# A change to a kernel

A Trainium2 kernel in raw Bass. Each change is traced through the code before it is run; then its result is given, and at the end why.

## The inputs

From the reference program:

~~~python
kernel_name = 'mk_decoder_postln_d1_seqx_r8_32a30b'
~~~

The reference program's inputs, by name, type and shape:

~~~text
x: float32 [16, 64, 256]
ctx_2048: float32 [16, 64, 256]
L0_attn_Wq: float32 [256, 1536]
L0_attn_Wk: float32 [256, 1536]
L0_attn_Wv: float32 [256, 384]
L0_attn_Wb: float32 [256, 12]
L0_attn_Wa: float32 [256, 12]
L0_attn_Wg: float32 [256, 384]
L0_attn_Wo: float32 [384, 256]
L0_attn_conv_wq: float32 [1536, 4]
L0_attn_conv_wk: float32 [1536, 4]
L0_attn_conv_wv: float32 [384, 4]
L0_attn_A_log: float32 [12]
L0_attn_dt_bias: float32 [12]
L0_attn_norm_w: float32 [32]
L0_xattn_ln_w: float32 [256]
L0_xattn_ln_b: float32 [256]
L0_xattn_wq: float32 [2048, 256]
L0_xattn_wq_scale: float32 []
L0_xattn_q_in_scale: float32 [256]
L0_xattn_wqx: float32 [2048, 256]
L0_xattn_wqx_scale: float32 []
L0_xattn_qx_in_scale: float32 [256]
L0_xattn_wk: float32 [1024, 256]
L0_xattn_wk_scale: float32 []
L0_xattn_k_in_scale: float32 [256]
L0_xattn_wv: float32 [1024, 256]
L0_xattn_wv_scale: float32 []
L0_xattn_v_in_scale: float32 [256]
L0_xattn_w_kv_x: float32 [2048, 256]
L0_xattn_qln_w: float32 [128]
L0_xattn_qln_b: float32 [128]
L0_xattn_kln_w: float32 [128]
L0_xattn_kln_b: float32 [128]
L0_xattn_qxln_w: float32 [128]
L0_xattn_qxln_b: float32 [128]
L0_xattn_kxln_w: float32 [128]
L0_xattn_kxln_b: float32 [128]
L0_xattn_wproj: float32 [256, 4096]
L0_xattn_proj_w_scale: float32 []
L0_xattn_proj_in_scale: float32 []
L0_xattn_proj_smooth: float32 [4096]
L0_ffn_gate_w: float32 [8, 256]
L0_ffn_expert_fc1: float32 [8, 176, 256]
L0_ffn_expert_fc2: float32 [8, 176, 256]
L0_ffn_expert_proj: float32 [8, 256, 176]
L0_ffn_shared_fc1: float32 [704, 256]
L0_ffn_shared_fc2: float32 [704, 256]
L0_ffn_shared_proj: float32 [256, 704]
L0_ffn_shared_gate_w: float32 [1, 256]
~~~

## The kernel

This version passes the check below. Parts that the changes do not touch are left out, as marked.

~~~python
from contextlib import ExitStack
from itertools import chain
import numpy as np
import concourse.bass as bass
from concourse import mybir
F32 = mybir.dt.float32
F16 = mybir.dt.float16
BF16 = mybir.dt.bfloat16
U16 = mybir.dt.uint16
U32 = mybir.dt.uint32
ALU = mybir.AluOpType
ACT = mybir.ActivationFunctionType
AX = mybir.AxisListType
P = 128
T = 64
D = 256
KT = D // P
NTOK = 1024
NT = NTOK // P
H = 12
DV = 32
HV = H * DV
NPAIR = H // 2
CH1 = 24 + 2 * H * P + 2 * HV
WS = 64.0
BLK = 32
NBLK = P // BLK
# ... lines 28 to 33 stand in the diff
    def value(self, per, k=0):
        base = self.off * per + k
        return base if self.reg is None else self.reg * (self.stride * per) + base
    def before(self, n=1):
# ... lines 38 to 44 left out
class Signal:
    def __init__(self, sem, per):
        self.sem, self.per = sem, per
    def wait(self, eng, t, k):
        if t.exists:
            eng.wait_ge(self.sem, t.value(self.per, k))
    def count(self, eng, t, k):
        if t.reg is None:
            return t.value(self.per, k)
        reg = eng.alloc_register(f"count_{eng.bass.next_id()}")
        eng.reg_mov(reg, t.value(self.per, k))
        return eng.snap(reg, min_val=0)
class Chain:
    def __init__(self, eng, sem):
        self.eng, self.sem, self.n = eng, sem, 0
# ... lines 60 to 63 left out
class TileChain:
    def __init__(self, eng, sem):
        self.eng, self.sem, self.per, self.n, self.t = eng, sem, 0, 0, None
# ... lines 67 to 74 left out
    def wait(self, n=None):
        self.eng.wait_ge(self.sem, self.t.value(self.per, self.n if n is None else n))
# ... lines 77 to 79 left out
def over(ap, axis, shape):
    return ap.unsqueeze(axis).broadcast_to(shape)
# ... lines 82 to 91 left out
def weave(*programs):
    programs = list(programs)
    while programs:
# ... lines 95 to 101 stand in the diff
        def pb(name):
            return ctx.enter_context(nc.psum_tensor(name, [P, 512], F32))
        def sem(name):
# ... lines 105 to 116 stand in the diff
        cw = sb("cw", [27, 4])
        consts = sb("consts", [2 * P + 3 * T])
# ... lines 119 to 175 left out
        NW = 4
        wcut = [0, 24 + 512 * 1, 24 + 512 * 3, 24 + 512 * 5, CH1]
        s_w = [sem(f"w1_loaded{i}") for i in range(NW)]
        s_xh, s_xl, s_wh, s_wl = sem("xh_done"), sem("xl_done"), sem("wh_done"), sem("wl_done")
# ... lines 180 to 186 left out
        gg_ready, gg_done = sig("gg_ready", 1), sig("gg_done", 1)
        tap_done, conv_done, summed, silu_done = sig("tap_done", 7), sig("conv_done", 7), sig("conv_summed", 7), sig("silu_done", 7)
# ... lines 189 to 203 left out
        with nc.Block() as block:
            @block.sync
            def _(sp):
                sp.dma_start(xT32[:], io["xT"].rearrange("(k p) n -> p k n", p=P)).then_inc(s_x, 16)
                w1 = io["w1"].rearrange("(k p) n -> p k n", p=P)
                for i in range(NW):
                    sp.dma_start(w32[:, :, wcut[i]:wcut[i + 1]], w1[:, :, wcut[i]:wcut[i + 1]]).then_inc(s_w[i], 16)
                    if i == 0:
                        sp.dma_start(consts[:], io["consts"]).then_inc(s_c, 16)
                        for dst, src in ((eyes[:].rearrange("p a b -> p (a b)"), "eyes"), (cw[:], "convw"), (dtb[:], "dtb"),
                                         (alog[:], "alog"), (normw[:], "normw")):
# ... lines 215 to 221 stand in the diff
                    scaled, ue_read, stored, y_before, y_now, xf_before, yd_now, sol_before = (
                        (s.sem, s.count(sp, n, k)) if n.exists else None for s, n, k in waits)
                    sp.wait_ge(*scaled)
                    if b4.exists:
                        sp.wait_ge(*ue_read)
                    for b in range(NBLK):
                        c = b * BLK
                        sp.dma_start(UD[b].rearrange("h s t -> s h t"),
                                     UP[c:c + BLK, t.parity, :, 0, c:c + BLK]).then_inc(ud_stored.sem, 16)
                    sp.wait_ge(*stored)
                    if b4.exists:
                        sp.wait_ge(*y_before)
# ... lines 234 to 245 stand in the diff
                    else:
                        sp.wait_ge(s_zero, 3)
                    for b in range(NBLK):
                        c = b * BLK
# ... lines 250 to 256 stand in the diff
                yd_stored.wait(sp, Tile(NT - 1), 32)
                xf_loaded.wait(sp, Tile(NT - 1), 16 * NBLK)
            @block.tensor
            def _(pe):
# ... lines 261 to 266 left out
                pe.wait_ge(s_wh, 1)
                pe.wait_ge(s_wl, 1)
# ... lines 269 to 392 left out
            def _(act):
# ... lines 394 to 413 left out
                def taps(t, u):
                    proj_ready.wait(act, t, u + 1)
                    (silu_done.wait(act, t, u - 1) if u >= 2 else silu_done.wait(act, t.before(), 7))
                    for dst, tap in ((acc, 0), (far, 3)):
                        for c in range(4 if u < 6 else 3):
                            i = act.activation(dst[:, u % 2, c, :], proj[u % 2][:, c * P:(c + 1) * P], ACT.Copy,
                                               scale=cw[:, 4 * u + c, 3 - tap:4 - tap])
                    i.then_inc(tap_done.sem, 1)
                def silu(t, u):
                    summed.wait(act, t, u + 1)
                    if u < 6:
                        (gram_ready.wait(act, t, u - 1) if u >= 2 else gram_ready.wait(act, t.before(), 5 + u))
                        (sq_done.wait(act, t, u - 1) if u >= 2 else sq_done.wait(act, t.before(), 5 + u))
                        act.activation(kq[:, u % 2].rearrange("p a b n -> p (a b n)"),
                                       acc[:, u % 2].rearrange("p c n -> p (c n)"), ACT.Silu,
                                       scale=1 / WS).then_inc(silu_done.sem, 1)
                    else:
                        vt_ready.wait(act, t.before(), 1)
                        act.activation(vT[:], acc[:, u % 2, 0:3, :], ACT.Silu, scale=1 / WS).then_inc(silu_done.sem, 1)
# ... lines 433 to 436 left out
                def gate(t):
# ... lines 438 to 447 stand in the diff
                            else:
                                gate(t)
                        if tf is not None and u == 4:
                            onT_ready.wait(act, tf, 1)
                            wo_ready.wait(act, tf.before(), 1)
                            act.activation(onh[:].rearrange("p c n -> p (c n)"), turn[:, 0:HV], ACT.Copy).then_inc(onh_done.sem, 1)
# ... lines 454 to 457 left out
                        if tf is not None and u == 1:
# ... lines 459 to 464 stand in the diff
                ch = Chain(pool, pch)
                pool.memset(ones[:], 1.0)
                pool.memset(epsc[:], EPS)
                ch(pool.memset(mhalf[:], -0.5))
# ... lines 469 to 479 left out
                def scale_u(tb):
                    gram_used.wait(pool, tb, 6)
                    bp_done.wait(pool, tb, 1)
                    summed.wait(pool, tb, 7)
# ... lines 484 to 510 left out
                def deviation(tf):
                    mv_done.wait(pool, tf, 1)
                    ec(pool.tensor_tensor(rs[:], mv[:, 1:2], epsc[:, 0:1], ALU.add))
                    pool.tensor_tensor(rs[:], rs[:], mhalf[:, 0:1], ALU.pow).then_inc(rs_done.sem, 1)
                def front(t, tb, tf):
# ... lines 516 to 527 stand in the diff
                        if t is not None:
                            summed.wait(pool, t, 4)
# ... lines 530 to 535 stand in the diff
                        gate_w(tb)
                    if t is not None:
                        sum_taps(t, 5)
# ... lines 539 to 544 stand in the diff
                        r = slice(b * T, (b + 1) * T)
                        pool.tensor_tensor(UP[r, tb.parity, :, 0, r], UP[r, tb.parity, :, 0, r],
                                           over(offblk[r, :], 1, [T, H, T]), ALU.mult).then_inc(u_masked.sem, 1)
                    u_masked.wait(pool, tb, 2)
                def gate_w(tb):
                    gg_done.wait(pool, tb, 1)
                    v = gs[:, tb.parity].rearrange("p (h d) -> p h d", h=H)
                    pool.tensor_tensor(v, v, over(normw[:], 1, [P, H, DV]), ALU.mult).then_inc(gsn_done.sem, 1)
                woven_tiles(pool, front)
            @block.vector
            def _(v):
                ch = Chain(v, dch)
                v.wait_ge(s_xh, 1)
                v.tensor_tensor(xl[:], xT32[:], xh[:], ALU.subtract).then_inc(s_xl, 1)
                def w_low(i):
                    v.wait_ge(s_wh, i + 1)
# ... lines 561 to 681 left out
                def end(t, part):
# ... lines 683 to 696 left out
                    elif part == 3:
                        onh_done.wait(v, t, 1)
                        wo_ready.wait(v, t.before(), 1)
                        v.tensor_tensor(onl[:].rearrange("p c n -> p (c n)"), turn[:, 0:HV],
                                        onh[:].rearrange("p c n -> p (c n)"), ALU.subtract).then_inc(onl_done.sem, 1)
                    elif part == 4:
                        wo_ready.wait(v, t, 1)
                        v.scalar_tensor_tensor(y[:], sol[1][:, 0:D], 1 / WS, xt, ALU.mult, ALU.add).then_inc(res_done.sem, 1)
# ... lines 705 to 708 left out
                    else:
                        rs_done.wait(v, t, 1)
                        v.tensor_scalar(xt, y[:], mv[:, 0:1], rs[:, 0:1], ALU.subtract, ALU.mult).then_inc(x1_done.sem, 1)
                def ending(tf, part):
# ... lines 713 to 718 stand in the diff
                    early_ends = {5: 3, 6: 4}
                    if t is not None:
                        cc.start(t)
# ... lines 722 to 738 stand in the diff
                            end(tf, early_ends[u])
# ... lines 740 to 748 left out
                        if t is not None and u == 6:
# ... lines 750 to 760 stand in the diff
    ahead(Tile(0))
    def whole(n):
        t = n // UN
        unit(Tile(n - 1) if n else None, Tile(n), Tile(n + 1) if n + 1 < UN * NT else None,
# ... lines 765 to 767 left out
    with eng.Fori(0, NT - 3) as i:
        for u in range(2 * UN, 3 * UN):
            unit(Tile(u - 1, i, UN), Tile(u, i, UN), Tile(u + 1, i, UN), Tile(1, i, 1) if u % UN == 1 else None)
    for n in range(UN * (NT - 1), UN * NT):
        whole(n)
    unit(Tile(UN * NT - 1), None, None, None)
# ... lines 774 to 780 stand in the diff
        def pb(name):
            return ctx.enter_context(nc.psum_tensor(name, [P, 512], F32))
        def sem(name):
# ... lines 784 to 801 stand in the diff
        rinsc = sb("rinsc", [8])
# ... lines 803 to 828 left out
        y = sb("y2", [D])
# ... lines 830 to 840 stand in the diff
        dch, pch = sem("dve_setup2"), sem("pool_setup2")
# ... lines 842 to 852 left out
        def turned(c):
# ... lines 854 to 867 stand in the diff
                if n is not None and n.reg is None:
                    step(n.off)
                unit(l, n, m, te)
            return both
# ... lines 872 to 899 stand in the diff
                for t in range(NT):
                    pe.wait_ge(s_xn, t + 1)
                    if t >= 2:
                        pe.wait_ge(s_ln, t - 1)
                    for k in range(KT):
                        i = pe.transpose(pj[t % 2][:, k * P:(k + 1) * P], xn[:, t, k * P:(k + 1) * P], ident[:])
                    i.then_inc(s_xT, 1)
                def chunk(n, c):
                    u = n.off % UN
                    if c == 0:
                        v_used.wait(pe, n.before(), 1)
                    elif c == 3:
# ... lines 912 to 919 stand in the diff
                    if is_self(u):
                        s = (0, 0, 2, 3)[c]
                        terms = [(xq[:, bass.ds(tile, 1), s, k, :].rearrange("p a n -> p (a n)"), w[:, u, c, k, :])
                                 for k in range(KT) for w in (w2h, w2l)]
# ... lines 924 to 936 left out
                def turn(n, c):
# ... lines 938 to 941 left out
                    for j in range(4):
                        dst = bank[:, j * P:(j + 1) * P]
                        if c < 2:
                            dst = bank[:, j // 2 * D:(j // 2 + 1) * D].rearrange("p (b h s) -> p h b s", b=2, h=2)[:, j % 2]
# ... lines 946 to 975 left out
                def project(te, l):
# ... lines 977 to 983 stand in the diff
                def ahead(n):
                    for c in range(4):
                        chunk(n, c)
# ... lines 987 to 1006 left out
                        scores(m)
# ... lines 1008 to 1056 stand in the diff
                    for h in range(4):
                        i = act.activation(sq[:, c, h], pj[c][:, h * P:(h + 1) * P], ACT.Square, scale=P ** -0.5,
                                           accum_out=ms[:, c, h:h + 1])
                    i.then_inc(ms_done.sem, 1)
                def affine(n, c):
# ... lines 1062 to 1065 left out
                    if c == 2:
                        dst = kT[:, n.parity].rearrange("p g n -> p (g n)")
                    else:
                        dst = qT[:, n.parity, 2 * c:2 * c + 2].rearrange("p g b h s -> p (g b h s)")
                    act.activation(dst, turned(c)[:], ACT.Identity, bias=lnp[:, 2 * j + 1:2 * j + 2],
                                   scale=lnp[:, 2 * j:2 * j + 1]).then_inc(tq_used.sem, 1)
# ... lines 1072 to 1081 left out
                def unit(l, n, m, te):
# ... lines 1083 to 1094 left out
                    if n is not None:
                        pt_ready.wait(act, n, 1)
                        pv_ready.wait(act, n.before(), 1)
                        act.activation(PT[:], ptb[:], ACT.Copy).then_inc(pt_used.sem, 1)
                skewed_units(act, ahead, with_setup(step, unit))
            @block.gpsimd
            def _(pool):
                ch = Chain(pool, pch)
                ch(pool.memset(mhalf[:], -0.5))
                pool.wait_ge(s_c2, 1)
                for t in range(NT):
                    pool.wait_ge(s_mv, t + 1)
                    ch(pool.tensor_scalar(rs[:, t], mv[:, t, 1:2], EPS, 1.0, ALU.add, ALU.mult))
                    pool.tensor_tensor(rs[:, t], rs[:, t], mhalf[:, 0:1], ALU.pow).then_inc(s_rs, 1)
                def by_input(t):
                    pool.wait_ge(s_ln, t + 1)
# ... lines 1111 to 1129 stand in the diff
                    j = (0 if is_self(n.off % UN) else 1) + (2 if c == 2 else 0)
                    pc(pool.tensor_tensor(rq[:, c], ms[:, c], epsw[:, j:j + 1].broadcast_to([P, 4]), ALU.add))
# ... lines 1132 to 1137 left out
                def unit(l, n, m, te):
# ... lines 1139 to 1143 left out
                    if n is not None:
                        rc_done.wait(pool, n, 1)
                        v = sc[:, n.parity].rearrange("p (g t) -> p g t", t=T)
                        pool.tensor_tensor(v, v, over(rc[:], 2, [P, 8, T]), ALU.mult).then_inc(p_done.sem, 1)
                    if te is not None:
                        tc.start(te)
                        mv_done.wait(pool, te, 1)
                        tc(pool.tensor_tensor(rs[:, 0], mv[:, 0, 1:2], spare[:], ALU.add))
                        pool.tensor_tensor(rs[:, 0], rs[:, 0], mhalf[:, 0:1], ALU.pow).then_inc(rs_done.sem, 1)
                skewed_units(pool, ahead, with_setup(step, unit))
# ... lines 1154 to 1160 stand in the diff
                ch(v.reciprocal(rsm[:], smooth))
                v.tensor_scalar(rsm[:, 16:], rsm[:, 16:], 1 / WS, None, ALU.mult)
# ... lines 1163 to 1166 left out
                v.memset(epsw[:, 3:4], EPS * WS * WS).then_inc(s_c2, 1)
                def quantise(yv, mg, last):
# ... lines 1169 to 1172 left out
                    ch2(v.tensor_tensor(yv, yv, mg, ALU.add))
                    v.tensor_tensor(yv, yv, mg, ALU.subtract).then_inc(last["sem"], 1)
# ... lines 1175 to 1208 stand in the diff
                    ch(v.bn_stats(st[:, t], X[:, t, :]))
                    v.bn_aggr(mv[:, t], st[:, t]).then_inc(s_mv, 1)
                for t in range(NT):
# ... lines 1212 to 1218 stand in the diff
                    tq_ready.wait(v, n.before(), c + 1)
                    v.tensor_tensor(qn[:, c].rearrange("p (h d) -> p h d", d=P), pj[c][:].rearrange("p (h d) -> p h d", d=P),
                                    over(rq[:, c], 2, [P, 4, P]), ALU.mult).then_inc(qn_done.sem, 1)
# ... lines 1222 to 1224 left out
                def spread(n):
# ... lines 1226 to 1230 left out
                    v.tensor_tensor(sc[:, n.parity].rearrange("p (g t) -> p g t", t=T), s3, over(mx[:], 2, [P, 8, T]),
                                    ALU.subtract).then_inc(sub_done.sem, 1)
# ... lines 1233 to 1250 left out
                def unit(l, n, m, te):
# ... lines 1252 to 1260 left out
                    if te is not None:
# ... lines 1262 to 1264 left out
                        v.scalar_tensor_tensor(y[:], ptb[:, 0:D], pscale[:, 0:1], xt, ALU.mult, ALU.add).then_inc(yt_done.sem, 1)
# ... lines 1266 to 1271 left out
                    if te is not None:
# ... lines 1273 to 1282 stand in the diff
NC3 = 6
# ... lines 1284 to 1295 left out
def stage3(nc, io, X, out):
    with ExitStack() as ctx:
        def sb(name, shape, dt=F32):
            return ctx.enter_context(nc.sbuf_tensor(name, [P] + shape, dt))
        def pb(name):
            return ctx.enter_context(nc.psum_tensor(name, [P, 512], F32))
        def sem(name):
            return ctx.enter_context(nc.semaphore(name))
        def sig(name, per):
            return Signal(sem(name), per)
        NSLOT = 4
        raw = sb("raw3", [NSLOT, 2 * 2 * FC])
# ... lines 1308 to 1316 left out
        xh = sb("x3h", [KT, NTOK], F16)
        xl = sb("x3l", [KT, NTOK], F16)
# ... lines 1319 to 1343 left out
        s_id, s_wr = sem("ident3_loaded"), sem("wr_loaded")
        NU = NC3 + NG3
        s_raw = [sem(f"raw3_loaded{i}") for i in range(NSLOT)]
        s_hi, s_lo, s_wrh, s_wrl = sem("w3_hi"), sem("w3_lo"), sem("wr_hi"), sem("wr_lo")
# ... lines 1348 to 1356 left out
        def raw_here(eng, n):
            eng.wait_ge(s_raw[n % NSLOT], 16 * (n // NSLOT + 1))
# ... lines 1359 to 1361 left out
        with nc.Block() as block:
# ... lines 1363 to 1460 left out
                def cut(n):
                    raw_here(act, n)
                    if n < NC3:
                        dst, src = wuh[:, n].rearrange("p k n -> p (k n)"), raw[:, n % NSLOT, 0:4 * FC]
                    else:
                        b = 4 * (n - NC3)
                        m = min(4, NB3 - b)
                        dst, src = wdh[:, b:b + m].rearrange("p n c -> p (n c)"), raw[:, n % NSLOT, 0:m * D]
                    act.activation(dst, src, ACT.Copy, scale=WS).then_inc(s_hi, 1)
# ... lines 1470 to 1485 left out
                def high(t, g):
                    t_ready.wait(act, t, g + 1)
                    two_before(act, down_done, t, g, NG3)
                    q, n = (t.parity + g) % 2, min(4, NB3 - 4 * g) * P
                    act.activation(hTh[:, q, 0:n], tb_[q][:, 0:n], ACT.Copy).then_inc(hi_done.sem, 1)
# ... lines 1491 to 1512 left out
            def _(v):
# ... lines 1514 to 1516 left out
                def cut(n):
                    v.wait_ge(s_hi, n + 1)
                    if n < NC3:
                        c = slice(0, 4 * FC)
                        hi, lo = (w[:, n].rearrange("p k n -> p (k n)") for w in (wuh, wul))
                    else:
                        b = 4 * (n - NC3)
                        m = min(4, NB3 - b)
                        c = slice(0, m * D)
                        hi, lo = (w[:, b:b + m].rearrange("p n c -> p (n c)") for w in (wdh, wdl))
                    v.scalar_tensor_tensor(lo, raw[:, n % NSLOT, c], WS, hi, ALU.mult, ALU.subtract).then_inc(s_lo, 1)
# ... lines 1528 to 1576 left out
                def low(t, g):
                    hi_done.wait(v, t, g + 1)
                    two_before(v, down_done, t, g, NG3)
                    q, n = (t.parity + g) % 2, min(4, NB3 - 4 * g) * P
                    v.tensor_tensor(hTl[:, q, 0:n], tb_[q][:, 0:n], hTh[:, q, 0:n], ALU.subtract).then_inc(lo_done.sem, 1)
                def finish(t):
# ... lines 1583 to 1585 left out
                    v.scalar_tensor_tensor(y[:], yb[t.parity][:, 0:D], 1 / WS, xt, ALU.mult, ALU.add).then_inc(yt_done.sem, 1)
# ... lines 1587 to 1602 left out
                skewed_tiles(v, front)
# ... lines 1604 to 1611 stand in the diff
    from concourse.bass_utils import run_bass_kernel_spmd as run
    A = {k: np.asarray(v) for k, v in inputs.items()}
    L = lambda n: A["L0_attn_" + n]
    rows = lambda a: np.ascontiguousarray(np.broadcast_to(a.reshape(1, -1), (P, a.size)))
    cuts = lambda a: [a[:, h * P:(h + 1) * P] for h in range(H)]
    q, k = cuts(L("Wq")), cuts(L("Wk"))
    cq, ck = [c.reshape(H, P, 4) for c in (L("conv_wq"), L("conv_wk"))]
    w1 = [L("Wb"), L("Wa")]
# ... lines 1620 to 1638 left out
    Y = lambda n: A["L0_xattn_" + n]
    wqT, wqxT, wkT, wvT, wkvxT = (Y(n).T for n in ("wq", "wqx", "wk", "wv", "w_kv_x"))
    w2 = []
    for q_, k_, v_ in ((wqT, wkT, wvT), (wqxT, wkvxT[:, :G * P], wkvxT[:, G * P:])):
        for half in range(2):
# ... lines 1644 to 1646 left out
    prm2 = [cols(Y("ln_w"), 2), cols(Y("ln_b"), 2)]
# ... lines 1648 to 1664 left out
    feed, io = {}, {}
# ... lines 1666 to 1668 left out
        io[n] = nc.dram_tensor("in_" + n, a.shape, F32, kind="ExternalInput").ap()
# ... lines 1670 to 1673 left out
~~~

## The check

Each version is built for the chip and then run in the instruction-level simulator with its race detector on. The run must end, and the outputs must be finite and agree with the reference within bounds. A version can fail by a data race, a semaphore race, a deadlock, NaN or inf, wrong values, a read of memory that it has not written, or a refusal by the build. The simulator fills memory that was never written with NaN and refuses most reads of bytes that still belong to an earlier tile.

## Change 1, to the kernel above

~~~diff
--- before.py
+++ after.py
@@ -28,6 +28,10 @@
 YP = NBLK * H
 SOLVE = 4
 EPS = 1e-5
+G = 8
+UN = 4
+CH2 = 4 * 512
+EARLY = UN * 4
 class Tile:
     def __init__(self, off, reg=None, stride=2):
         self.off, self.reg, self.stride = off, reg, stride
@@ -95,7 +99,109 @@
         for p in list(programs):
             if next(p, "end") == "end":
                 programs.remove(p)
-def stage1(nc, io, X):
+class WeightCut:
+    NSLOT = 4
+    def __init__(self, nc, ctx, io):
+        def sb(name, shape):
+            return ctx.enter_context(nc.sbuf_tensor(name, [P] + shape, F32))
+        def sem(name):
+            return ctx.enter_context(nc.semaphore(name))
+        self.io = io
+        chunk = KT * 512
+        halves = UN * 4 * chunk // 2
+        self.region = sb("region", [self.NSLOT * chunk + 2 * halves])
+        at = self.NSLOT * chunk
+        self.raw = self.region[:, 0:at].rearrange("p (s k n) -> p s k n", k=KT, n=512)
+        self.w2h, self.w2l = (
+            self.region[:, at + i * halves:at + (i + 1) * halves].bitcast(F16).rearrange(
+                "p (u c k n) -> p u c k n", u=UN, c=4, k=KT) for i in range(2))
+        self.wmean = sb("wmean", [self.NSLOT, 8])
+        self.prm = sb("prm", [12 + 8 + 6 + 32])
+        self.insc = self.prm[:, 4:12]
+        self.order = [("w", u, c) for u in range(UN) for c in range(4)] + [("ctx", k, 0) for k in range(2)] + \
+                     [("wp", k, 0) for k in range(8)]
+        self.prm_loaded = sem("prm_loaded")
+        self.loaded = [sem(f"raw_loaded{i}") for i in range(self.NSLOT)]
+        self.scaled, self.summed, self.mean_done = sem("w_scaled"), sem("w_summed"), sem("w_mean")
+        self.centered, self.high_done, self.low_done = sem("w_centered"), sem("w_hi"), sem("w_lo")
+    def chunks(self, what, *units):
+        return [n for n, k in enumerate(self.order) if k[0] == what and (k[1] in units or not units)]
+    def slot(self, n):
+        return self.raw[:, n % self.NSLOT]
+    def is_scaled(self, n):
+        what, u, c = self.order[n]
+        return what == "w" and (u < UN // 2 or c < 2)
+    def is_centered(self, n):
+        what, u, c = self.order[n]
+        return what == "w" and c < 3
+    def count(self, kind, n):
+        return sum(kind(m) for m in range(n + 1))
+    def scale_of(self, n):
+        return WS if self.order[n][0] == "w" and not self.is_scaled(n) else 1.0
+    def wait_loaded(self, eng, n):
+        eng.wait_ge(self.loaded[n % self.NSLOT], 16 * (n // self.NSLOT + 1))
+    def load(self, sp, n):
+        what, a, b = self.order[n]
+        if n >= self.NSLOT:
+            last = self.order[n - self.NSLOT][0]
+            sp.wait_ge(self.high_done if last == "wp" else self.low_done, n - self.NSLOT + 1)
+        dst = self.slot(n)
+        if what == "w":
+            src = self.io["w2"].rearrange("(k p) n -> p k n", p=P)[:, :, a * CH2 + b * 512:a * CH2 + (b + 1) * 512]
+        elif what == "ctx":
+            src = self.io["ctxT"].rearrange("(k p) n -> p k n", p=P)[:, :, a * 512:(a + 1) * 512]
+        else:
+            src = self.io["wproj"].rearrange("(n p) c -> p n c", p=P)[:, a * 4:(a + 1) * 4, :]
+            dst = dst.rearrange("p k n -> p (k n)").rearrange("p (n c) -> p n c", c=D)
+        sp.dma_start(dst, src).then_inc(self.loaded[n % self.NSLOT], 16)
+    def by_input(self, act, n):
+        self.wait_loaded(act, n)
+        if self.is_scaled(n):
+            _, u, c = self.order[n]
+            s = ((0, 0, 2, 3) if u < UN // 2 else (1, 1))[c]
+            for k in range(KT):
+                i = act.activation(self.slot(n)[:, k, :], self.slot(n)[:, k, :], ACT.Copy,
+                                   scale=self.insc[:, 2 * s + k:2 * s + k + 1])
+            i.then_inc(self.scaled, 1)
+    def mean(self, v, n):
+        if not self.is_centered(n):
+            return
+        if self.is_scaled(n):
+            v.wait_ge(self.scaled, self.count(self.is_scaled, n))
+        else:
+            self.wait_loaded(v, n)
+        means = self.wmean[:, n % self.NSLOT]
+        v.tensor_reduce(means, self.slot(n).rearrange("p k (h d) -> p (k h) d", d=P), AX.X, ALU.add).then_inc(self.summed, 1)
+        v.wait_ge(self.summed, self.count(self.is_centered, n))
+        v.tensor_scalar(means, means, -1.0 / P, None, ALU.mult).then_inc(self.mean_done, 1)
+    def center(self, pool, n):
+        if self.is_centered(n):
+            heads = self.slot(n).rearrange("p k (h d) -> p (k h) d", d=P)
+            pool.wait_ge(self.mean_done, self.count(self.is_centered, n))
+            pool.tensor_tensor(heads, heads, over(self.wmean[:, n % self.NSLOT], 2, [P, 8, P]), ALU.add).then_inc(self.centered, 1)
+    def high(self, act, n, dst):
+        src = self.slot(n)
+        if self.order[n][0] == "wp":
+            src = src.rearrange("p k n -> p (k n)")
+        if self.is_scaled(n):
+            act.wait_ge(self.scaled, self.count(self.is_scaled, n))
+        if self.is_centered(n):
+            act.wait_ge(self.centered, self.count(self.is_centered, n))
+        act.activation(dst, src, ACT.Copy, scale=self.scale_of(n)).then_inc(self.high_done, 1)
+    def low(self, v, n, high, dst):
+        v.wait_ge(self.high_done, n + 1)
+        v.scalar_tensor_tensor(dst, self.slot(n), self.scale_of(n), high, ALU.mult, ALU.subtract).then_inc(self.low_done, 1)
+    def act_step(self, act, n):
+        if n + 1 < EARLY:
+            self.by_input(act, n + 1)
+        _, u, c = self.order[n]
+        self.high(act, n, self.w2h[:, u, c])
+    def dve_step(self, v, n):
+        if n + 1 < EARLY:
+            self.mean(v, n + 1)
+        _, u, c = self.order[n]
+        self.low(v, n, self.w2h[:, u, c], self.w2l[:, u, c])
+def stage1(nc, io, X, cut):
     with ExitStack() as ctx:
         def sb(name, shape, dt=F32):
             return ctx.enter_context(nc.sbuf_tensor(name, [P] + shape, dt))
@@ -105,12 +211,16 @@
             return ctx.enter_context(nc.semaphore(name))
         def sig(name, per):
             return Signal(sem(name), per)
-        xT32 = sb("xT32", [KT, NTOK])
-        xh = sb("xh", [KT, NTOK], F16)
-        xl = sb("xl", [KT, NTOK], F16)
-        w32 = sb("w32", [KT, CH1])
-        wh = sb("wh", [KT, CH1], F16)
-        wl = sb("wl", [KT, CH1], F16)
+        def part(start, words):
+            return cut.region[:, start:start + words], start + words
+        w32, at = part(0, KT * CH1)
+        xT32, at = part(at, KT * NTOK)
+        wh, at = part(at, KT * CH1 // 2)
+        wl, at = part(at, KT * CH1 // 2)
+        xh, at = part(at, KT * NTOK // 2)
+        xl, at = part(at, KT * NTOK // 2)
+        w32, xT32 = (a.rearrange("p (k n) -> p k n", k=KT) for a in (w32, xT32))
+        wh, wl, xh, xl = (a.bitcast(F16).rearrange("p (k n) -> p k n", k=KT) for a in (wh, wl, xh, xl))
         wo32 = sb("wo32", [3, D])
         woh = sb("woh", [3, D], F16)
         wol = sb("wol", [3, D], F16)
@@ -215,7 +325,8 @@
                             sp.dma_start(dst, io[src]).then_inc(s_c, 16)
                 sp.dma_start(X[:], io["x"].rearrange("(t p) d -> p t d", p=P)).then_inc(s_X, 16)
                 sp.dma_start(wo32[:], io["wo"].rearrange("(k p) n -> p k n", p=P)).then_inc(s_wo, 16)
-                def back(t):
+                sp.dma_start(cut.prm[:], io["prm2"]).then_inc(cut.prm_loaded, 16)
+                def back(t, while_eliminated=(), while_stored=()):
                     b4 = t.before()
                     waits = [(u_scaled, t, 2), (ue_loaded, b4, 32), (ud_stored, t, 16 * NBLK), (y_done, b4, 1),
                              (y_done, t, 1), (xf_loaded, b4, 16 * NBLK), (yd_stored, t, 32), (sol_ready, b4, SOLVE - 1)]
@@ -234,12 +345,16 @@
                     for odd in range(2):
                         sp.dma_start(Ue[odd * YP:(odd + 1) * YP].rearrange("p s t -> p (s t)"),
                                      UD.rearrange("b h s t -> (b h) (s t)")).then_inc(ue_loaded.sem, 16)
+                    for n in while_eliminated:
+                        cut.load(sp, n)
                     sp.wait_ge(*y_now)
                     if b4.exists:
                         sp.wait_ge(*xf_before)
                     for odd in range(2):
                         sp.dma_start(YD.rearrange("b h (s a) t -> a (b h) s t", a=2)[odd],
                                      Yn[odd * YP:(odd + 1) * YP]).then_inc(yd_stored.sem, 16)
+                    for n in while_stored:
+                        cut.load(sp, n)
                     sp.wait_ge(*yd_now)
                     if b4.exists:
                         sp.wait_ge(*sol_before)
@@ -250,7 +365,16 @@
                         sp.dma_start(Xf[c:c + BLK, :, c:c + BLK],
                                      YD[b].rearrange("h s t -> s h t")).then_inc(xf_loaded.sem, 16)
                 def front(t, tb, tf):
-                    if tb is not None:
+                    if t is not None and t.reg is None and t.off == NT - 1:
+                        sp.wait_ge(s_wh, NW + 1)
+                        sp.wait_ge(s_wl, NW + 1)
+                        for n in range(cut.NSLOT):
+                            cut.load(sp, n)
+                    if tb is not None and t is None:
+                        back(tb, range(cut.NSLOT, 7), range(7, 8))
+                        for n in range(8, EARLY):
+                            cut.load(sp, n)
+                    elif tb is not None:
                         back(tb)
                 woven_tiles(sp, front)
                 ud_stored.wait(sp, Tile(NT - 1), 16 * NBLK)
@@ -438,10 +562,20 @@
                     gg_ready.wait(act, t, 1)
                     on_done.wait(act, t.before(2), 1)
                     act.activation(gs[:, t.parity, :], proj[1][:, 0:HV], ACT.Silu, scale=1 / WS).then_inc(gg_done.sem, 1)
+                def cut_steps(t, tb, point):
+                    if t is None:
+                        early = {0: (0, 3), 4: (3, 4), 7: (4, 7)} if tb is not None else {0: (7, 13), 4: (13, 14), 7: (14, 16)}
+                        for n in range(*early.get(point, (0, 0))):
+                            cut.act_step(act, n)
                 def front(t, tb, tf):
                     if t is not None:
                         taps(t, 0)
+                    if t is None and tb is not None:
+                        act.wait_ge(cut.prm_loaded, 16)
+                        gg_ready.wait(act, tb, 1)
+                        cut.by_input(act, 0)
                     for u in range(7):
+                        cut_steps(t, tb, u)
                         if t is not None:
                             if u < 6:
                                 taps(t, u + 1)
@@ -459,6 +593,7 @@
                             sol_ready.wait(act, tf, SOLVE)
                             act.activation(sqo[:], sol[0][:, 0:HV], ACT.Square,
                                            scale=DV ** -0.5).then_inc(sqo_done.sem, 1)
+                    cut_steps(t, tb, 7)
                 woven_tiles(act, front)
             @block.gpsimd
             def _(pool):
@@ -516,12 +651,14 @@
                     if tb is not None:
                         scale_u(tb)
                         head_scales(tb)
+                    center(t, tb, 0)
                     if t is not None:
                         sum_taps(t, 0)
                         sum_taps(t, 1)
                         sum_taps(t, 2)
                     if tf is not None:
                         rms(tf)
+                    center(t, tb, 1)
                     if t is not None:
                         sum_taps(t, 3)
                     if tb is not None:
@@ -530,6 +667,7 @@
                         else:
                             rr_done.wait(pool, tf, 1)
                         mask_u(tb)
+                    center(t, tb, 2)
                     if t is not None:
                         sum_taps(t, 4)
                     if tb is not None:
@@ -539,6 +677,12 @@
                         sum_taps(t, 6)
                     if tf is not None:
                         deviation(tf)
+                    center(t, tb, 3)
+                def center(t, tb, point):
+                    if t is None:
+                        early = {0: (0, 3), 2: (3, 5), 3: (5, 8)} if tb is not None else {0: (8, 14), 1: (14, 16)}
+                        for n in range(*early.get(point, (0, 0))):
+                            cut.center(pool, n)
                 def mask_u(tb):
                     ud_stored.wait(pool, tb, 16 * NBLK)
                     for b in range(2):
@@ -713,6 +857,14 @@
                     if tf is not None:
                         end(tf, part)
                         yield
+                def cut_steps(t, tb, point):
+                    if t is None:
+                        if tb is not None and point == "w1":
+                            cut.mean(v, 0)
+                        early = {"w1": (0, 1), "w2": (1, 2), 1: (2, 3), 6: (3, 4), 7: (4, 7)} if tb is not None else \
+                            {"w1": (7, 9), "w2": (9, 11), "w3": (11, 13), 2: (13, 14), 6: (14, 15), 7: (15, 16)}
+                        for n in range(*early.get(point, (0, 0))):
+                            cut.dve_step(v, n)
                 def front(t, tb, tf):
                     elim = {0: (5, 9), 1: (9, 16), 2: (16, 22), 3: (22, 27), 4: (27, 31)}
                     ends = {2: 2, 6: 5}
@@ -722,17 +874,21 @@
                     if tb is not None:
                         bc.start(tb)
                     for u in range(7):
+                        cut_steps(t, tb, u)
                         if tf is not None and u == 0:
                             sol_use(tf, 1)
+                            cut_steps(t, tb, "w1")
                         if t is not None and u == 0:
                             weave(conv(t, 0))
                         if tf is not None and u == 0:
                             sol_use(tf, 2)
+                            cut_steps(t, tb, "w2")
                         if u == 0:
                             weave(conv(t, 1) if t is not None else iter(()),
                                   eliminate(tb, 0, 5) if tb is not None else iter(()))
                         if tf is not None and u == 0:
                             sol_use(tf, 3)
+                            cut_steps(t, tb, "w3")
                         if tb is not None and u == 0:
                             v_scale(tb)
                         if tf is not None and u in early_ends:
@@ -750,11 +906,9 @@
                             norms_out(t)
                         if tf is not None and u in ends:
                             end(tf, ends[u])
+                    cut_steps(t, tb, 7)
                 woven_tiles(v, front)
-G = 8
-UN = 4
 NH2 = 32
-CH2 = 4 * 512
 F8MAX = 448.0
 QSCALE = P ** -0.5
 def skewed_units(eng, ahead, unit):
@@ -774,7 +928,7 @@
     unit(None, None, None, Tile(NT - 1))
 def last_unit(t):
     return Tile(t.off * UN + UN - 1, t.reg, UN)
-def stage2(nc, io, X):
+def stage2(nc, io, X, cut):
     with ExitStack() as ctx:
         def sb(name, shape, dt=F32):
             return ctx.enter_context(nc.sbuf_tensor(name, [P] + shape, dt))
@@ -784,18 +938,14 @@
             return ctx.enter_context(nc.semaphore(name))
         def sig(name, per):
             return Signal(sem(name), per)
-        NSLOT = 4
-        raw = sb("raw", [NSLOT, KT, 512])
-        w2h = sb("w2h", [UN, 4, KT, 512], F16)
-        w2l = sb("w2l", [UN, 4, KT, 512], F16)
+        w2h, w2l = cut.w2h, cut.w2l
         wp = sb("wp", [NH2, D], F16)
         ch_ = sb("ctxh", [KT, NTOK], F16)
         cl_ = sb("ctxl", [KT, NTOK], F16)
-        wmean = sb("wmean", [NSLOT, 8])
         ident = sb("ident2", [P])
-        prm = sb("prm", [12 + 8 + 6 + 32])
+        prm = cut.prm
         lnw, lnb = prm[:, 0:2], prm[:, 2:4]
-        insc = prm[:, 4:12]
+        insc = cut.insc
         lnp = prm[:, 12:20]
         wsc = prm[:, 20:26]
         smooth = prm[:, 26:58]
@@ -830,11 +980,7 @@
         pj = [pb("pjA"), pb("pjB"), pb("pjC")]
         tq, scb, ptb = pb("tq"), pb("scb"), pb("ptb")
         pv = [pb("pv0"), pb("pv1")]
-        s_prm, s_id = sem("prm_loaded"), sem("ident_loaded")
-        NCH = UN * 4 + 2 + 8
-        s_raw = [sem(f"raw_loaded{i}") for i in range(NSLOT)]
-        s_scaled, s_centered, s_hi, s_lo = sem("w_scaled"), sem("w_centered"), sem("w_hi"), sem("w_lo")
-        s_mean, s_xs = sem("w_mean"), sem("x_by_input")
+        s_id, s_xs = sem("ident_loaded"), sem("x_by_input")
         s_c2 = sem("const2_done")
         s_mv, s_rs, s_xn, s_xT, s_xq = sem("pre_mv"), sem("pre_rs"), sem("pre_xn"), sem("pre_xT"), sem("pre_xq")
         s_ln = sem("pre_ln")
@@ -854,14 +1000,8 @@
             return pj[c] if c else tq
         def is_self(u):
             return u < UN // 2
-        order = [("w", u, c) for u in range(2) for c in range(4)] + [("ctx", k, 0) for k in range(2)] + \
-                [("w", u, c) for u in range(2, 4) for c in range(4)] + [("wp", k, 0) for k in range(8)]
-        done_before = {}
-        for n, key in enumerate(order):
-            done_before[key] = n + 1
-        chunks = lambda what, *units: [n for n, k in enumerate(order) if k[0] == what and (k[1] in units or not units)]
-        cuts = {0: chunks("w", 1), 1: chunks("ctx") + chunks("w", 2), 2: chunks("w", 3)}
-        proj_cuts = {3 + j: chunks("wp")[4 * j:4 * j + 4] for j in range(2)}
+        cuts = {1: cut.chunks("ctx")}
+        cuts.update({3 + j: cut.chunks("wp")[4 * j:4 * j + 4] for j in range(2)})
         quants = {2: [1], 3: [2], 4: [3, 4], 5: [5], 6: [6, 7]}
         def with_setup(step, unit):
             def both(l, n, m, te):
@@ -872,28 +1012,9 @@
         with nc.Block() as block:
             @block.sync
             def _(sp):
-                sp.dma_start(prm[:], io["prm2"]).then_inc(s_prm, 16)
                 sp.dma_start(ident[:], io["consts"][:, 0:P]).then_inc(s_id, 16)
-                w2 = io["w2"].rearrange("(k p) n -> p k n", p=P)
-                cx = io["ctxT"].rearrange("(k p) n -> p k n", p=P)
-                wpv = io["wproj"].rearrange("(n p) c -> p n c", p=P)
-                for n, (what, a, b) in enumerate(order):
-                    if n >= NSLOT:
-                        last = order[n - NSLOT][0]
-                        sp.wait_ge(s_hi if last == "wp" else s_lo, n - NSLOT + 1)
-                    slot = raw[:, n % NSLOT]
-                    if what == "w":
-                        src = w2[:, :, a * CH2 + b * 512:a * CH2 + (b + 1) * 512]
-                    elif what == "ctx":
-                        src = cx[:, :, a * 512:(a + 1) * 512]
-                    else:
-                        src = wpv[:, a * 4:(a + 1) * 4, :]
-                        slot = slot.rearrange("p k n -> p (k n)").rearrange("p (n c) -> p n c", c=D)
-                    sp.dma_start(slot, src).then_inc(s_raw[n % NSLOT], 16)
-            def raw_here(eng, n):
-                eng.wait_ge(s_raw[n % NSLOT], 16 * (n // NSLOT + 1))
-            def centered(what, c):
-                return what == "w" and c < 3
+                for n in range(EARLY, len(cut.order)):
+                    cut.load(sp, n)
             @block.tensor
             def _(pe):
                 pe.wait_ge(s_id, 16)
@@ -912,8 +1033,8 @@
                         qn_done.wait(pe, n, 1)
                     else:
                         tq_used.wait(pe, n.before(), c + 1)
-                    if n.reg is None and n.off < UN:
-                        pe.wait_ge(s_lo, done_before[("w", u, c)])
+                    if n.reg is None and n.off == 2 and c == 2:
+                        pe.wait_ge(cut.low_done, EARLY + 2)
                     if n.reg is None and c == 0 and n.off % UN == 0 and n.off <= 2 * UN:
                         pe.wait_ge(s_xq, n.off // UN + 1 if n.off < 2 * UN else NT)
                     tile = tile_of(n)
@@ -977,7 +1098,7 @@
                     cat_done.wait(pe, last_unit(te), 1)
                     pt_used.wait(pe, last_unit(te) if l is None else l, 1)
                     if te.reg is None and te.off == 0:
-                        pe.wait_ge(s_hi, NCH)
+                        pe.wait_ge(cut.high_done, len(cut.order))
                     for h in range(NH2):
                         i = pe.matmul(ptb[:, 0:D], cat[:, h, :], wp[:, h, :], start=h == 0, stop=h == NH2 - 1)
                     i.then_inc(wp_ready.sem, 1)
@@ -1008,49 +1129,21 @@
                 skewed_units(pe, ahead, unit)
             @block.scalar
             def _(act):
-                act.wait_ge(s_prm, 16)
+                act.wait_ge(cut.prm_loaded, 16)
                 for t in range(NT):
                     act.wait_ge(s_xT, t + 1)
                     for k in range(KT):
                         i = act.activation(lnT[:, t, k], pj[t % 2][:, k * P:(k + 1) * P], ACT.Identity,
                                            bias=lnb[:, k:k + 1], scale=lnw[:, k:k + 1])
                     i.then_inc(s_ln, 1)
-                def by_input(n):
-                    what, a, b = order[n]
-                    raw_here(act, n)
-                    slot = raw[:, n % NSLOT]
-                    if what == "w" and (is_self(a) or b < 2):
-                        s = (1 if not is_self(a) else 0, 1 if not is_self(a) else 0, 2, 3)[b]
-                        for k in range(KT):
-                            i = act.activation(slot[:, k, :], slot[:, k, :], ACT.Copy, scale=insc[:, 2 * s + k:2 * s + k + 1])
-                        i.then_inc(s_scaled, 1)
-                def high(n):
-                    what, a, b = order[n]
-                    slot = raw[:, n % NSLOT]
-                    if what == "w" and (is_self(a) or b < 2):
-                        act.wait_ge(s_scaled, n_scaled(order, n))
-                    if centered(what, b):
-                        act.wait_ge(s_centered, n_centered(order, n))
-                    k = WS if what == "w" and not is_self(a) and b >= 2 else 1.0
-                    if what == "w":
-                        dst = w2h[:, a, b]
-                    elif what == "ctx":
-                        dst = ch_[:, :, a * 512:(a + 1) * 512]
-                    else:
-                        dst = wp[:, a * 4:(a + 1) * 4, :].rearrange("p n c -> p (n c)")
-                        slot = slot.rearrange("p k n -> p (k n)")
-                    act.activation(dst, slot, ACT.Copy, scale=k).then_inc(s_hi, 1)
-                def cut(ns):
-                    for j, n in enumerate(ns):
-                        if j == 0:
-                            by_input(n)
-                        if j + 1 < len(ns):
-                            by_input(ns[j + 1])
-                        high(n)
                 def step(n):
-                    cut(cuts.get(n, []))
-                    cut(proj_cuts.get(n, []))
-                cut(chunks("w", 0))
+                    for m in cuts.get(n, []):
+                        cut.wait_loaded(act, m)
+                        what, a, _ = cut.order[m]
+                        if what == "ctx":
+                            cut.high(act, m, ch_[:, :, a * 512:(a + 1) * 512])
+                        else:
+                            cut.high(act, m, wp[:, a * 4:(a + 1) * 4, :].rearrange("p n c -> p (n c)"))
                 def mean_square(n, c):
                     q_ready.wait(act, n, c + 1)
                     rq_done.wait(act, n.before(), c + 1)
@@ -1111,19 +1204,10 @@
                     for s in range(4):
                         i = pool.tensor_tensor(xq[:, t, s], lnT[:, t], over(rinsc[:, 2 * s:2 * s + 2], 2, [P, KT, P]), ALU.mult)
                     i.then_inc(s_xs, 1)
-                def center(ns):
-                    for n in ns:
-                        if centered(*order[n][::2]):
-                            heads = raw[:, n % NSLOT].rearrange("p k (h d) -> p (k h) d", d=P)
-                            pool.wait_ge(s_mean, n_centered(order, n))
-                            pool.tensor_tensor(heads, heads, over(wmean[:, n % NSLOT], 2, [P, 8, P]),
-                                               ALU.add).then_inc(s_centered, 1)
                 def step(n):
-                    center(cuts.get(n, []))
                     for t in quants.get(n + 1, []):
                         by_input(t)
                 by_input(0)
-                center(chunks("w", 0))
                 pc = TileChain(pool, pun)
                 def inv_dev(n, c):
                     ms_done.wait(pool, n, c + 1)
@@ -1154,7 +1238,7 @@
             @block.vector
             def _(v):
                 ch = Chain(v, dch)
-                v.wait_ge(s_prm, 16)
+                v.wait_ge(cut.prm_loaded, 16)
                 v.memset(spare[:], EPS)
                 v.reciprocal(rinsc[:], insc)
                 v.tensor_tensor(pscale[:], wsc[:, 4:5], wsc[:, 5:6], ALU.mult)
@@ -1175,34 +1259,12 @@
                 def quant_x(t):
                     v.wait_ge(s_xs, t + 1)
                     quantise(xq[:, t].rearrange("p s k n -> p (s k) n"), mag[:], {"chain": ch, "sem": s_xq})
-                def center(n):
-                    what, a, b = order[n]
-                    slot = raw[:, n % NSLOT]
-                    if not centered(what, b):
-                        return
-                    if is_self(a) or b < 2:
-                        v.wait_ge(s_scaled, n_scaled(order, n))
-                    else:
-                        raw_here(v, n)
-                    heads = slot.rearrange("p k (h d) -> p (k h) d", d=P)
-                    ch(v.tensor_reduce(wmean[:, n % NSLOT], heads, AX.X, ALU.add))
-                    v.tensor_scalar(wmean[:, n % NSLOT], wmean[:, n % NSLOT], -1.0 / P, None, ALU.mult).then_inc(s_mean, 1)
-                def low(n):
-                    what, a, b = order[n]
-                    v.wait_ge(s_hi, n + 1)
-                    k = WS if what == "w" and not is_self(a) and b >= 2 else 1.0
-                    hi, lo = (w2h[:, a, b], w2l[:, a, b]) if what == "w" else (
-                        ch_[:, :, a * 512:(a + 1) * 512], cl_[:, :, a * 512:(a + 1) * 512])
-                    v.scalar_tensor_tensor(lo, raw[:, n % NSLOT], k, hi, ALU.mult, ALU.subtract).then_inc(s_lo, 1)
-                def cut(ns):
-                    for j, n in enumerate(ns):
-                        if j == 0:
-                            center(n)
-                        if j + 1 < len(ns):
-                            center(ns[j + 1])
-                        low(n)
                 def step(n):
-                    cut(cuts.get(n, []))
+                    for m in cuts.get(n, []):
+                        what, a, _ = cut.order[m]
+                        if what == "ctx":
+                            half = slice(a * 512, (a + 1) * 512)
+                            cut.low(v, m, ch_[:, :, half], cl_[:, :, half])
                     for t in quants.get(n, []):
                         quant_x(t)
                 for t in range(NT):
@@ -1212,7 +1274,6 @@
                     v.wait_ge(s_rs, t + 1)
                     v.tensor_scalar(xn[:, t], X[:, t, :], mv[:, t, 0:1], rs[:, t], ALU.subtract, ALU.mult).then_inc(s_xn, 1)
                 quant_x(0)
-                cut(chunks("w", 0))
                 uc, qc, tc = TileChain(v, dun), TileChain(v, dqu), TileChain(v, dti)
                 def scale(n, c):
                     rq_done.wait(v, n, c + 1)
@@ -1273,10 +1334,6 @@
                         rs_done.wait(v, te, 1)
                         v.tensor_scalar(xt, y[:], mv[:, 0, 0:1], rs[:, 0], ALU.subtract, ALU.mult).then_inc(x2_done.sem, 1)
                 skewed_units(v, ahead, with_setup(step, unit))
-def n_scaled(order, n):
-    return sum(w == "w" and (u < UN // 2 or c < 2) for w, u, c in order[:n + 1])
-def n_centered(order, n):
-    return sum(w == "w" and c < 3 for w, u, c in order[:n + 1])
 E = 8
 FE = 176
 FC = 2 * FE
@@ -1604,8 +1661,9 @@
 def program(nc, io, outs):
     with ExitStack() as ctx:
         X = ctx.enter_context(nc.sbuf_tensor("X", [P, NT, D], F32))
-        stage1(nc, io, X)
-        stage2(nc, io, X)
+        cut = WeightCut(nc, ctx, io)
+        stage1(nc, io, X, cut)
+        stage2(nc, io, X, cut)
         stage3(nc, io, X, outs[0])
 def kernel(**inputs):
     import concourse.bacc as bacc
~~~

### Trace

1. Hunks, in order.
- Constants: G, UN, CH2, EARLY = 16 move up.
- `WeightCut`: `region`, `wmean`, `prm`, and the semaphores `prm_loaded`, `raw_loaded0..3`, `w_scaled`, `w_summed`, `w_mean`, `w_centered`, `w_hi`, `w_lo`.
- stage1: w32, xT32, wh, wl, xh, xl become views of `region`.
- stage1 SP: prm load, chunks 0..15. ACT, Pool and DVE: cut steps in the last two fronts.
- stage2: own setup of w2 removed; order becomes w 0..15, ctx 16..17, wp 18..25; new PE waits.
- `program`: `cut` lives through all three stages.

2. Layout of `region`. chunk = 2*512 = 1024 words, halves = 16*1024/2 = 8192, total 4096+16384 = 20480 words. CH1 = 24+3072+768 = 3864. w32 is 0..7728, xT32 ..9776, wh ..13640, wl ..17504, xh ..18528, xl ..19552. Every view fits. Raw slots lie on 0..4096, w2h chunk n on 4096+512n, w2l chunk n on 12288+512n. A bitcast of F32 words to F16 doubles the count: wh has 7728 halves = 2*3864, and w2h has 16384 = 4*4*2*512. Shapes agree.

3. May raw loads 0..3 overwrite w32? SP waits `s_wh` and `s_wl` for NW+1 = 5 first. The four cuts plus a fifth, presumably wo, produce these; the producer lines are left out. With five increments, ACT and DVE reads of w32 have finished. xT32 is read by the xh and xl splits, and DVE's `s_xl` instruction precedes its w_low ones, so it is covered as well.

4. Are wh, wl, xh, xl still read by PE when w2 is written? ACT high(0..6) writes 4096..7680, only dead w32. Chunk 7 reaches 8192 (xT32), and chunk 11, at 9728..10240, first touches wh; that is in the final front. DVE low(0) writes 12288..12800, inside wh, during the front with tb = 7. Its `v.wait_ge(self.high_done, n + 1)` follows ACT's `gg_ready.wait(act, tb, 1)`, the gate projection of tile 7. Could the 24 beta/alpha columns be projected later? high(0) also waits `centered`, and Pool centers after `scale_u(tb)`, which holds `bp_done.wait(pool, tb, 1)`. The Trainium skill's TensorE page has matmuls completing in program order, so earlier projections are done too.

5. Chunk counters. Scaled: u 0,1 all c, u 2,3 c 0,1. Centered: c < 3. Chunk 0: scaled 1, summed 1, mean 1, centered 1. Chunk 4: scaled 5, centered 4. Chunk 14: unscaled, centered 12, so DVE waits `loaded[2]` >= 64 after loads 2, 6, 10, 14. The reduce and the scaling of `means` are separated by the wait on `summed`, which covers the same-engine read that the Vector page warns of. Reuse of wmean: mean(4) needs scaled(4), load(4), low_done 1, high(0), centered 1; Pool's read is finished.

6. Does the front (None, 7, 6) lock up? ACT: by_input(0), then steps 0,1,2. Pool: scale_u, head_scales, then centers 0,1,2. DVE w1: mean 0, mean 1, low 0; w2: mean 2, low 1. high(2) needs mean_done 3, given at w2; low(2) comes at point 1. SP: Ue loads are issued before `while_eliminated`, so eliminate(tb, 0, 5) is not held. Loads 4,5,6 need low_done 1,2,3, all reached by DVE point 1. `y_now` follows from elimination through u = 4. Load 7 needs low_done 4, DVE point 6, from high(3) at ACT point 4; by_input(4) needs only load 4. Nothing in this chain needs load 7.

7. Same front, later part. Pool point 2 centers 4 and waits mean_done 4, which DVE gives at point 6 in mean(4). That precedes DVE's `ends` part 5 and Pool's `deviation(tf)`, so `mv_done` and `rs_done` can follow. Points 7/3: DVE mean 5, low 4, mean 6, low 5, low 6; Pool centers 5,6; ACT steps 4,5,6. by_input(7) needs load 7, free by then. SP next finishes Xf and issues 8 onward, load 8 on low_done 5.

8. Final front (None, None, 7). ACT point 0: steps 7..12. DVE w1 7,8, w2 9,10, w3 11,12, giving means through 13. Pool point 0 centers 8..13 before rms. Load 13 needs low_done 10, available at w2. DVE point 2: mean 14, then low 13 waits for high(13), ACT point 4. Between them ACT needs `sol_ready` for SOLVE, fed by sol_use 3, which DVE issued before w3. The onh wait comes after ACT's point 4 step, so DVE's part 2 is not in a circle. DVE point 6, low(14), waits for ACT point 7; ACT must first pass onh, which depends on DVE part 2 at u = 2, already issued. Pool center 14 needs mean 14 and rms, both reachable. ACT lines 454 to 457 are left out; a wait there on DVE's last parts would close a cycle, but none is printed.

9. SP issues chunks 0..3 only for `t.reg is None and t.off == NT - 1`. If `woven_tiles` ran tile 7 inside its Fori, they would never be loaded and ACT would hang. Those lines are left out, so this stays open as a risk.

10. Stage 2. Load 16 needs low_done 13, met; load 20 follows ctx and uses low_done 17; load 22 follows wp 18 and uses high_done 19. ACT step(1) handles ctx with `wait_loaded`, and DVE low waits high_done 17, 18. PE waits low_done 18 at unit 2, c = 2, the first use of ctx if its chunks go 0,1,2,3 as in `ahead`. step(1) comes before the unit bodies on ACT and DVE. Project waits high_done 26 = len(order), with wp in steps 3 and 4. w2h/w2l are finished in stage1, and DVE's low(15) is in its stream before the block ends.

11. New operands: ACT scale is a [P,1] slice of prm, waited on by `prm_loaded`; Pool touches only SBUF; by_input scales in place at one shape. The w2 arithmetic is unchanged from the removed functions.

12. Space. Stage 2 keeps its 80 KiB. Stage 1 grows by 928 words plus 360 B. Stage 3 now also carries 81920+128+232 B. Its printed parts are raw3 22528, x3h/x3l 8192, wuh/wul about 33792, plus wd and X; the whole sum cannot be formed and seems likely to fit.

13. Weighing. No printed line yields a fault. The riskiest new access is DVE's low(0) over wh, closed by `act.wait_ge(self.centered, ...)` and `gg_ready.wait(act, tb, 1)`. Remaining doubts are the hidden `woven_tiles`, hidden ACT lines, and stage 3 space. The forecast is a pass.

Verdict before the run: it passes the check (chance of passing: 75 in 100).

### Result

The version failed with a data race.

~~~text
PsumBankConflict: PSUM bank conflict (core 0): PE WRITE(pjA) and the earlier Activation READ(pjA) both use PSUM bank 0, partitions 0-31, and nothing orders them: the earlier instruction is Activation instruction #639 and engine PE is only synchronized with Activation instructions through #637.
Prior Instruction I-7702 : ACT Activation out=[dt.float32@lnT_set+1664:[[2048, 128], [1, 128]]] in=[dt.float32@pjA_set+128:[[512, 128], [1, 128]], dt.float32@prm_set+3:[[58, 128], [1, 1]], dt.float32@prm_set+1:[[58, 128], [1, 1]], 0] func=ActivationFunctionType.Identity  update:S[pre_ln]++1
Current Instruction I-6346 :  PE Matmult wait:S[pre_xq]>=1 out=[dt.float32@pjA_set:[[512, 128], [1, 512]]] in=[dt.float16@region_set+8192:[[40960, 128], [1, 512]], dt.bfloat16@xq_set:[[8192, 128], [1, 128]]] start_tensor_calc=True stop_tensor_calc=False tile_size=(128, 128) tile_position=(0, 0) 
~~~

## Trying a fix

The message names PE's first chunk matmul, waiting `pre_xq` >= 1 and writing `pjA`, against ACT's read of `pjA` that writes `lnT` at 1664 = 6*256 + 128, so t = 6, k = 1. PE's transpose loop waits `s_ln` only up to t - 1 = 6 (at t = 7), which covers ACT through t = 5, #637; t = 6 is #638 and #639. `s_xq` >= 1 needs only tile 0. Removing `pe.wait_ge(s_lo, done_before[("w", u, c)])` set it off: that count followed stage 2's `high` instructions, issued by ACT after the whole `lnT` loop. A repair must order PE behind the last reads of both `pj` banks, `s_ln` 7 for `pjA` and 8 for `pjB`. One wait for `NT` after the transposes covers both, before any chunk.

~~~diff
--- before.py
+++ after.py
@@ -1026,4 +1026,5 @@
                         i = pe.transpose(pj[t % 2][:, k * P:(k + 1) * P], xn[:, t, k * P:(k + 1) * P], ident[:])
                     i.then_inc(s_xT, 1)
+                pe.wait_ge(s_ln, NT)
                 def chunk(n, c):
                     u = n.off % UN
~~~

ACT raises `s_ln` to 8 using only `prm_loaded` and `s_xT`, and all eight `s_xT` increments precede the new wait, so no circle arises. Chunk writes to `pjA` and `pjB` then follow every `lnT` read. `pjC`, `tq` and the rest have no printed use in the setup. The w2 halves were finished before stage 2's block. The remaining risk is another ordering that the removed waits supplied, or a fault in stage 3 that this one hid; both look less likely than a pass. Chance of passing: 85 in 100.

The patched version passed the check.

The run confirms that one wait on `s_ln` removes the conflict and that the check shows no second fault; the patched version was not run on a chip. It cures the fault and keeps the weight cutting in stage 1. No run tested `pjB` on its own, but tile 7 is read from it. It waits for slightly more than the rule asks: the c = 0 chunk needs only 7. Waiting for 7 there and for 8 before c = 1 would also do.

## Why change 1 failed

Two engines that use one PSUM bank and quadrant need an order between them, even where their bytes differ. Here the bytes overlap too: the matmul writes columns 0 to 511 of `pjA`, and the read takes columns 128 to 255. Here the rule falls on the handover of the `pj` banks from the pre-norm loop to the projections.

Before the change, unit 0's chunks inherited that order. DVE's `low` waited `s_hi`, and ACT raised it in `cut(chunks("w", 0))`, behind its whole loop. The wait that remains before unit 0's first chunk leads from `quant_x(0)` through `s_xs` and Pool's `by_input(0)` to the first tile alone.

The PSUM page of the Trainium skill makes a TensorE write against a ScalarE read in one bank and quadrant a hardware error with wrong read data, so a run on a chip could end with that error and wrong values in `lnT` if the two overlap in time. If the matmul's write lands before the read, `lnT` takes projection values with no collision at all. Neither was tried on a chip.

The trace in hindsight. Step 10 went wrong. It checked the new wait, "PE waits low_done 18 at unit 2, c = 2", for its data but never asked what the deleted `pe.wait_ge(s_lo, ...)` for units 0 to 3 had also ordered. That w2 is ready in stage 1 does not make that wait dispensable. No step visited the printed PE loop, `if t >= 2: pe.wait_ge(s_ln, t - 1)`, or asked which banks unit 0 takes over. Step 13's "No printed line yields a fault" is therefore false. The layout of step 2 and the counts of step 5 hold, but they concern SBUF and the order of the weight chunks, not PSUM reuse.

To carry over. When a change removes a wait because its data are now ready earlier, list every order that the wait gave through other engines, and check the last trips of a loop that reuses banks against the next user of those banks.
